# Conditioned transformer block with modulated normalisation, masked attention and feed-forward

A Trainium2 kernel in raw Bass, and a series of changes to it. Each change is traced through the code, then its result is given.

The kernel runs a transformer block whose normalised activations are scaled and shifted by values computed from `cond`, and whose two residual branches are gated the same way. Operands are split into a rounded high part and a low remainder, so each projection is a sum of float32r products accumulated in PSUM. Attention is a software pipeline over 32 heads: PE forms scores of head n, transposed scores of head n - 1 and weighted values of head n - 2, while ACT takes exponentials, DVE and Pool form the low parts in `pt_lo`, and SP moves the `q_st` and `k_st` stacks. Buffers such as `pt`, `csum` and `mneg` have two slots chosen by head parity. Semaphore counts that grow by a fixed amount per head, such as `max_used` by 8 and `exp_done` by 5, order the engines.

## The inputs

The reference program's inputs, by name, type and shape:

~~~text
x: float32 [2, 1024, 288]
cond_1152: float32 [2, 288]
L0_cond_Wq: float32 [288, 288]
L0_cond_Wk: float32 [288, 288]
L0_cond_Wv: float32 [288, 288]
L0_cond_Wp: float32 [288, 288]
L0_cond_bp: float32 [288]
L0_cond_W1: float32 [288, 1152]
L0_cond_b1: float32 [1152]
L0_cond_W2: float32 [1152, 288]
L0_cond_b2: float32 [288]
L0_cond_Wa: float32 [288, 1728]
L0_cond_ba: float32 [1728]
~~~

## The kernel

This version passes the check below. Parts that the changes do not touch are left out, as marked.

~~~python
import numpy as np
import concourse.bass as bass
from concourse import mybir
def conditioned_transformer_block(nc, x, cond, Wq, Wk, Wv, Wp, bp, W1, b1, W2, b2, Wa, ba, out):
    f32, f32r, bf16, f16 = mybir.dt.float32, mybir.dt.float32r, mybir.dt.bfloat16, mybir.dt.float16
    ALU, ACT, AX = mybir.AluOpType, mybir.ActivationFunctionType, mybir.AxisListType
    B, L, D = x.shape
    P = nc.NUM_PARTITIONS
    H = 16
    HD = D // H
    F = W1.shape[1]
    EPS = 1e-6
    SCALE = 1.0 / float(np.sqrt(HD))
    NEG = -1e30
    TILES = B * L // P
    TQ = L // P
    CHUNK = 512
    CT = CHUNK // P
    FULL = D // P
    REM = D - FULL * P
    XC = D + 2 * REM
    RR = 3 * REM
    RB = RR + 2
    MF = F // P
    QKP = [P, P, P, P, 2 * D - 4 * P]
    QK_RUNS = [[(max(a, lo) - a, min(a + rows, hi) - max(a, lo), w, max(a, lo) - lo)
                for w, (lo, hi) in enumerate(((0, D), (D, 2 * D))) if max(a, lo) < min(a + rows, hi)]
               for a, rows in zip(range(0, 5 * P, P), QKP)]
    HEADS = B * H
    SR = 3 * HD
    SM = SR + 2
    VP = HD + 1
    KC = 96
    NK = D // KC
    GROUPS = [[0], [1, 7], [2, 6], [3, 5], [4]]
    GW = [sum(L - P * kt for kt in g) for g in GROUPS]
    GOFF = [sum(GW[:g]) for g in range(len(GROUPS))]
    NG = len(GROUPS)
    PCOLS = sum(GW)
    KOFF = {}
    for g, kts in enumerate(GROUPS):
        at = GOFF[g]
        for kt in kts:
            KOFF[kt] = at
            at += L - P * kt
    ORDER = [7, 3, 6, 2, 5, 1, 4, 0]
    GROUP_OF = {kt: g for g, kts in enumerate(GROUPS) for kt in kts}
    VECTOR_LOS, POOL_LOS = [1, 3], [0, 2, 4]
    qk_dram = nc.dram_tensor("qk_scratch", [2, 2, B * D, L], f32).ap()
    cursor = [nc.sbuf_base + 63 & ~63]
    def place(name, shape, dt, at=None):
        size = int(np.prod(shape[1:])) * (2 if dt in (bf16, f16) else 4)
        where = cursor[0] if at is None else at[0]
        t = nc.alloc_sbuf_tensor_at(name, shape, dt, offset=where)
        (cursor if at is None else at)[0] = where + (size + 31 & ~31)
        return t
    x_sb = place("x_sb", [P, TILES, D], f32)
    ctx_at = [cursor[0]]
    ctx_sb = place("ctx_sb", [P, TQ, B, D], f32)
    gate = place("gate", [P, B, 2, D], f32)
    modv = place("modv", [P, B, 3, 4], f32)
    mod_now = place("mod_now", [P, 3, 4], f32)
    stats = place("stats", [P, TILES, 6], f32)
    lnv = place("lnv", [P, 6, TILES], f32)
    xn = place("xn", [P, 2, CT, XC], f32)
    y = place("y", [P, 2, 3, CHUNK], f32)
    xh = place("xh", [P, 2, FULL, CHUNK], f32r)
    xl = place("xl", [P, 2, FULL, CHUNK], f32r)
# ... lines 69 to 79 left out
    a1 = [area]
    wqkv_h = place("wqkv_h", [P, FULL, 3 * D], f32r, a1)
    wqkv_l = place("wqkv_l", [P, FULL, 3 * D], f32r, a1)
    wqkv_r = place("wqkv_r", [P, 3 * D], f32r, a1)
    raw = place("raw", [P, 3, 4 * D], f32, a1)
    qk_st = place("qk_st", [P, 5, 2, CHUNK], f32r, a1)
# ... lines 86 to 118 left out
    with ExitStack() as ctx:
        ps = ctx.enter_context(nc.psum_tensor("ps", [P, 8, 512], f32))
        def sem(name):
            return ctx.enter_context(nc.semaphore(name))
# ... lines 123 to 130 left out
        ln_step, std_ready, mod_copied, xn_ready, t_ready, y_ready, xh_ready, xl_ready, xt_used = (sem(n) for n in (
            "ln_step", "std_ready", "mod_copied", "xn_ready", "t_ready", "y_ready", "xh_ready", "xl_ready", "xt_used"))
        qk_ready, qk_hi, qk_evac, v_ready, v_hi, v_evac, v_mid, v_split = (sem(n) for n in (
            "qk_ready", "qk_hi", "qk_evac", "v_ready", "v_hi", "v_evac", "v_mid", "v_split"))
        qk_out = [sem(f"qk_out{m}") for m in range(5)]
        stacks_in = [sem(f"stacks_in{r}") for r in range(4)]
# ... lines 137 to 146 left out
        def count(v):
            return max(v, 0) if isinstance(v, int) else v
# ... lines 149 to 154 left out
        Y_CREDIT, XL_CREDIT, XT_CREDIT, V_CREDIT, VS_CREDIT = 3, 6, 2, CT, 2
        WP_CREDIT, RES_CREDIT, H_CREDIT, HS_CREDIT, W2_CREDIT = CT, 2, 3, 3, 2
        def v_part(j, par, t):
            return lambda i: v_sb[:, bass.ds(H * j, H), CT * par + t, i * VP:i * VP + HD]
        def lo_part(engine, n, r, g):
            cols = slice(GOFF[g], GOFF[g] + GW[g])
            w = pt[:, r % 2, cols]
            return engine.tensor_tensor(pt_lo[:, r % 2, cols], w, w.bitcast(bf16).rearrange("p (n e) -> p n e", e=2)[:, :, 1],
                                        ALU.subtract)
        wp_stage = raw[:, :, 3 * D:4 * D]
        def stack(tensor, r):
            return tensor[64 * (r % 2):64 * (r % 2) + SM, r // 2, :]
        def load_weight(eng, dst, src, signal):
            n = src.shape[1]
            eng.dma_start(dst[:, 0:FULL, 0:n], src[0:FULL * P, :].rearrange("(k p) n -> p k n", p=P)).then_inc(signal, 16)
            for i in range(3):
                eng.dma_start(dst[i * REM:(i + 1) * REM, FULL, 0:n], src[FULL * P:D, :]).then_inc(signal, 16)
        def load_bias(eng, dst, src, signal):
            for i in range(2):
                eng.dma_start(dst[i:i + 1, :], src.rearrange("(a n) -> a n", a=1)).then_inc(signal, 16)
        @block.sync
        def _(sp):
# ... lines 177 to 193 left out
            def load_stacks(n, r):
                q, k = stack(q_st, r).bitcast(f32), stack(k_st, r).bitcast(f32)
                for part, (qe, ke) in enumerate(((0, 0), (1, 0), (0, 1))):
                    to = slice(part * HD, (part + 1) * HD)
                    sp.dma_start(q[to, :], qk_dram[qe, 0, bass.ds(n * HD, HD), :]).then_inc(stacks_in[r], 16)
                    sp.dma_start(k[to, :], qk_dram[ke, 1, bass.ds(n * HD, HD), :]).then_inc(stacks_in[r], 16)
            def maximum_rows(n, r):
                sp.wait_ge(mt_used, n + 1)
                for e in range(2):
                    sp.dma_start(stack(q_st, r)[SR + e:SR + e + 1, :].bitcast(f32),
                                 m_t[0:TQ, r % 2, e, :].bitcast(f32)).then_inc(m_rows[r], 16)
# ... lines 205 to 209 left out
            def sp_head(n, r):
                if not isinstance(n, int) or 1 <= n <= HEADS:
                    maximum_rows(n - 1, (r - 1) % 4)
                if not isinstance(n, int) or n + 2 < HEADS:
                    sp.wait_ge(st_ready, count(NG * (n - 1)))
                    load_stacks(n + 2, (r + 2) % 4)
# ... lines 216 to 223 left out
            load_weight(sp, raw1, W1, w1_in)
            load_bias(sp, raw1[RR:RB, FULL, :], b1, w1_in)
            sp.dma_start(raw2[:, :, :], W2.rearrange("(m p) n -> p m n", p=P)).then_inc(w2_in, 16)
            load_bias(sp, raw2b[RR:RB, :], b2, w2_in)
            with sp.Fori(0, B) as j:
                for par in range(2):
# ... lines 230 to 234 left out
        def _(pool):
            made = [0]
            def then_made(instruction):
                made[0] += 1
                instruction.then_inc(pool_made, 1)
# ... lines 240 to 253 left out
            def split_weight(hi_done, split, dst_h, dst_l, dst_r, src, n):
                pool.wait_ge(hi_done, 2)
                for k in range(FULL):
                    nc.gpsimd.tensor_tensor(dst_l[:, k, :], src[:, k, 0:n], dst_h[:, k, :].bitcast(f32), ALU.subtract).then_inc(split, 1)
                pool.wait_ge(split, FULL)
                nc.gpsimd.tensor_tensor(dst_r[REM:2 * REM, :], src[REM:2 * REM, FULL, 0:n],
                                        dst_r[REM:2 * REM, :].bitcast(f32), ALU.subtract).then_inc(split, 1)
                pool.wait_ge(split, FULL + 1)
            def lo_of_transposed(cc, par):
                for k in range(3):
                    pool.wait_ge(xh_ready, 3 * cc + k + 1)
                    if k < FULL:
                        nc.gpsimd.tensor_tensor(xl[:, par, k, :], y[:, par, k, :], xh[:, par, k, :].bitcast(f32),
                                                ALU.subtract).then_inc(xl_ready, 1)
                    else:
                        rows = slice(2 * REM, RR)
                        pool.wait_ge(xl_ready, 3 * cc + k + XL_CREDIT)
                        nc.gpsimd.tensor_tensor(xr[rows, par, :], y[rows, par, k, :], xr[rows, par, :].bitcast(f32),
                                                ALU.subtract).then_inc(xl_ready, 1)
                pool.wait_ge(xl_ready, 3 * (cc + 1) + XL_CREDIT)
            split_weight(wqkv_hi, wqkv_split, wqkv_h, wqkv_l, wqkv_r, raw, 3 * D)
            with pool.Fori(0, B) as j:
                for par in range(2):
                    lo_of_transposed(2 * j + par, par)
                for par in range(2):
                    for t in range(CT):
                        n = CT * (2 * j + par) + t
                        dst = v_part(j, par, t)
                        pool.wait_ge(v_evac, n + 1 + V_CREDIT)
                        nc.gpsimd.tensor_copy(dst(1), v_res[:, t % 2, :].rearrange("p (h d) -> p h d", h=H)).then_inc(v_mid, 1)
                        pool.wait_ge(v_mid, n + 1)
                        nc.gpsimd.tensor_tensor(dst(2), v_res[:, t % 2, :].rearrange("p (h d) -> p h d", h=H), dst(1),
                                                ALU.subtract).then_inc(v_split, 1)
            split_weight(wp_hi, wp_split, wp_h, wp_l, wp_r, wp_stage, D)
            def pool_lo(n, r, g):
                pool.wait_ge(exp_done, NG * n + g + 1)
                lo_part(nc.gpsimd, n, r, g).then_inc(lo_pool, 1)
            def pool_head(n, r):
                if not isinstance(n, int) or 2 <= n <= HEADS + 1:
                    pool_lo(n - 2, (r - 2) % 4, 4)
                if not isinstance(n, int) or 3 <= n <= HEADS + 2:
                    m, par = n - 3, (r - 3) % 2
                    pool.wait_ge(rden_ready, m + 1)
                    nc.gpsimd.tensor_tensor(
                        ctx_sb[:, :, :, :].rearrange("p i b d -> p i (b d)")[:, :, bass.ds(m * HD, HD)],
                        csum[:, par, :, 0:HD], rden[:, par, :].unsqueeze(2).to_broadcast([P, TQ, HD]), ALU.mult).then_inc(ctx_ready, 1)
                if not isinstance(n, int) or 1 <= n <= HEADS:
                    for g in (0, 2):
                        pool_lo(n - 1, (r - 1) % 4, g)
            for n in range(4):
                pool_head(n, n)
            with pool.Fori(1, HEADS // 4) as j:
                for r in range(4):
                    pool_head(4 * j + r, r)
            for n in range(HEADS, HEADS + 3):
                pool_head(n, n % 4)
            with pool.Fori(0, B) as j:
                for par in range(2):
                    lo_of_transposed(4 + 2 * j + par, par)
                for par in range(2):
                    for t in range(CT):
                        pool.wait_ge(res1_ready, CT * (2 * j + par) + t + 1 + WP_CREDIT)
                        xt = x_sb[:, bass.ds(TQ * j + CT * par + t, 1), :]
                        nc.gpsimd.tensor_tensor(xt, xt, res[:, t % 2:t % 2 + 1, :], ALU.add).then_inc(x2_ready, 1)
            split_weight(w1_hi, w1_split, w1_h, w1_l, w1_r, raw1, F)
            pool.wait_ge(w2_hi, 1)
            nc.gpsimd.tensor_tensor(w2_l[:, :, :], raw2[:, :, :], w2_h[:, :, :].bitcast(f32), ALU.subtract).then_inc(w2_split, 1)
            with pool.Fori(0, B) as j:
                for par in range(2):
                    lo_of_transposed(8 + 2 * j + par, par)
                for par in range(2):
                    c = 2 * j + par
                    for m in range(MF):
                        pool.wait_ge(hh_ready, MF * c + m + 1)
                        nc.gpsimd.tensor_tensor(h_l[:, m, :], hs[:, m % 3, :], h_h[:, m, :].bitcast(f32),
                                                ALU.subtract).then_inc(hl_ready, 1)
# ... lines 330 to 334 left out
        def _(act):
# ... lines 336 to 338 left out
            def round_weight(loaded, value, hi_done, dst_h, dst_r, src, n, rows):
                act.wait_ge(loaded, value)
                nc.scalar.activation(dst_h[:, :, :], src[:, 0:FULL, 0:n], ACT.Copy).then_inc(hi_done, 1)
                nc.scalar.activation(dst_r[0:rows, :], src[0:rows, FULL, 0:n], ACT.Copy).then_inc(hi_done, 1)
            def standard_deviation(value):
                act.wait_ge(ln_step, value)
                nc.scalar.activation(lnv[:, 4, :], lnv[:, 3, :], ACT.Sqrt).then_inc(std_ready, 1)
            def hi_of_transposed(cc, par):
                act.wait_ge(xt_used, cc - 2 + 1 + XT_CREDIT)
                for k in range(3):
                    act.wait_ge(y_ready, 3 * cc + k + 1 + Y_CREDIT)
                    if k < FULL:
                        nc.scalar.activation(xh[:, par, k, :], y[:, par, k, :], ACT.Copy).then_inc(xh_ready, 1)
                    else:
                        nc.scalar.activation(xr[0:RR, par, :], y[0:RR, par, k, :], ACT.Copy).then_inc(xh_ready, 1)
            round_weight(wqkv_in, 12 * 16, wqkv_hi, wqkv_h, wqkv_r, raw, 3 * D, RR)
            standard_deviation(TILES + 7)
            with act.Fori(0, B) as j:
                for par in range(2):
                    hi_of_transposed(2 * j + par, par)
                for par in range(2):
                    c = 2 * j + par
                    for m, rows in enumerate(QKP):
                        act.wait_ge(qk_out[m], 16 * len(QK_RUNS[m]) * c)
                        act.wait_ge(qk_ready, 5 * c + m + 1)
                        nc.scalar.activation(qk_st[0:rows, m, 0, :], ps[0:rows, 3 + m, :], ACT.Copy).then_inc(qk_hi, 1)
                    for t in range(CT):
                        act.wait_ge(v_ready, CT * c + t + 1)
                        nc.scalar.activation(v_part(j, par, t)(0), ps[:, 3 + t, 0:D].rearrange("p (h d) -> p h d", h=H),
                                             ACT.Copy).then_inc(v_hi, 1)
            round_weight(wp_in, 6 * 16, wp_hi, wp_h, wp_r, wp_stage, D, RB)
            def act_head(n, r):
                if isinstance(n, int) and not 1 <= n <= HEADS:
                    return
                m, par = n - 1, (r - 1) % 2
                act.wait_ge(pv_ready, count(m - 1))
                for g in range(NG):
                    act.wait_ge(st_ready, NG * m + g + 1)
                    nc.scalar.activation(pt[:, par, GOFF[g]:GOFF[g] + GW[g]],
                                         st_slot[((r - 1) % 4 + g) % 2][:, 0:GW[g]], ACT.Exp, scale=SCALE).then_inc(exp_done, 1)
# ... lines 379 to 396 left out
            nc.scalar.activation(w2_h[:, :, :], raw2[:, :, :], ACT.Copy).then_inc(w2_hi, 1)
            nc.scalar.activation(w2_r[RR:RB, :], raw2b[RR:RB, :], ACT.Copy).then_inc(w2_hi, 1)
            standard_deviation(TILES + 8 + TILES + 7)
            with act.Fori(0, B) as j:
                for par in range(2):
                    hi_of_transposed(8 + 2 * j + par, par)
                for par in range(2):
                    c = 2 * j + par
                    for m in range(MF):
                        act.wait_ge(w1_ready, MF * c + m + 1)
                        act.wait_ge(hl_ready, MF * c + m - 3 + 1 + HS_CREDIT)
                        nc.scalar.activation(hs[:, m % 3, :], ps[:, 3 + m % 3, :], ACT.Silu).then_inc(h_ready, 1)
        @block.vector
        def _(dve):
# ... lines 411 to 415 left out
            nc.vector.memset(minus1[:].bitcast(f32), -1.0)
            nc.vector.memset(xr[RR:RB, :, :].bitcast(f32), -1.0).then_inc(cond_rows, 1)
            def statistics(tiles_ready, done):
                for t in range(TILES):
# ... lines 420 to 435 left out
            def normalized_rows(j, par):
                for t in range(CT):
                    tile = TQ * j + CT * par + t
                    mean, rstd = lnv[:, 0, bass.ds(tile, 1)], lnv[:, 5, bass.ds(tile, 1)]
                    nc.vector.tensor_scalar(xn[:, par, t:t + 1, 0:D], x_sb[:, bass.ds(tile, 1), :], mean, rstd,
                                            ALU.subtract, ALU.mult).then_inc(xn_ready, 1)
                    nc.vector.tensor_scalar(xn[:, par, t, D:XC].rearrange("p (e c) -> p e c", e=2),
                                            x_sb[:, bass.ds(tile, 1), FULL * P:D].to_broadcast([P, 2, REM]), mean, rstd,
                                            ALU.subtract, ALU.mult).then_inc(xn_ready, 1)
            def transposed(cc, par, kind):
                for k in range(3):
                    rows = slice(0, P) if k < FULL else slice(0, RR)
                    dve.wait_ge(t_ready, 3 * cc + k + 1)
                    dve.wait_ge(xl_ready, 3 * (cc - 2) + k + 1 + XL_CREDIT)
                    if kind is None:
                        nc.vector.tensor_copy(y[rows, par, k, :], ps[rows, k, :]).then_inc(y_ready, 1)
                    else:
                        nc.vector.tensor_scalar(y[rows, par, k, :], ps[rows, k, :], mod_now[rows, k, kind + 1:kind + 2],
                                                mod_now[rows, k, kind:kind + 1], ALU.mult, ALU.add).then_inc(y_ready, 1)
            def modulation_of(j, value):
                nc.vector.tensor_copy(mod_now[:, 0:FULL, :], modv[:, bass.ds(j, 1), 0:FULL, :].rearrange("p a k g -> p (a k) g")).then_inc(mod_copied, 1)
                nc.vector.tensor_copy(mod_now[0:RR, FULL:3, :], modv[0:RR, bass.ds(j, 1), FULL:3, :].rearrange("p a k g -> p (a k) g")).then_inc(mod_copied, 1)
                dve.wait_ge(mod_copied, value)
            def bias_rows(hi_done, dst_r, src):
                dve.wait_ge(hi_done, 2)
                nc.vector.scalar_tensor_tensor(dst_r[RR:RB, :], dst_r[RR:RB, :].bitcast(f32), ident[RR:RB, RR + 1:RR + 2],
                                               src[RR:RB, ...], ALU.mult, ALU.subtract).then_inc(bias_split, 1)
            statistics(lambda t: dve.wait_ge(x_in[t // CT], 16), 0)
            dve.wait_ge(silu_c, 1)
            dve.wait_ge(cond_rows, 2)
            for k in range(NK):
                rows = KC + 1 if k == 0 else KC
                nc.vector.tensor_copy(sc_b[0:rows, k, :, :], sc_t[0:rows, k, :].unsqueeze(2).to_broadcast([rows, B, P])).then_inc(silu_c, 1)
            dve.wait_ge(mod_mm, 1)
            mod_ps = ps[:, 0, 0:12 * B].rearrange("p (k g b) -> p k g b", k=3, g=4)
            for b in range(B):
                for rows, ks in ((slice(0, P), slice(0, FULL)), (slice(0, RR), slice(FULL, 3))):
                    nc.vector.tensor_copy(modv[rows, b, ks, 0::2], mod_ps[rows, ks, 0::2, b]).then_inc(mod_ready, 1)
                    nc.vector.tensor_scalar(modv[rows, b, ks, 1::2], mod_ps[rows, ks, 1::2, b], 1.0, None, ALU.add).then_inc(mod_ready, 1)
# ... lines 475 to 480 left out
            with dve.Fori(0, B) as j:
# ... lines 482 to 486 left out
                for par in range(2):
                    c = 2 * j + par
                    for m, rows in enumerate(QKP):
                        dve.wait_ge(qk_hi, 5 * c + m + 1)
                        nc.vector.tensor_tensor(qk_st[0:rows, m, 1, :], ps[0:rows, 3 + m, :], qk_st[0:rows, m, 0, :].bitcast(f32),
                                                ALU.subtract).then_inc(qk_evac, 1)
                    for t in range(CT):
                        dve.wait_ge(v_hi, CT * c + t + 1)
                        dve.wait_ge(v_split, CT * c + t - 2 + 1 + VS_CREDIT + 1)
                        nc.vector.tensor_tensor(v_res[:, t % 2, :].rearrange("p (h d) -> p h d", h=H),
                                                ps[:, 3 + t, 0:D].rearrange("p (h d) -> p h d", h=H), v_part(j, par, t)(0),
                                                ALU.subtract).then_inc(v_evac, 1)
            dve.wait_ge(gate_mm, 1)
            for b in range(B):
                for i in range(2):
                    nc.vector.tensor_copy(gate[:, b, i, :], ps[:, 2 * b + i, 0:D]).then_inc(gate_ready, 1)
            bias_rows(wp_hi, wp_r, wp_stage[:, FULL, :])
            for m in range(5):
# ... lines 505 to 508 left out
            nc.vector.memset(q_st[:].bitcast(f32), 1.0)
            nc.vector.memset(k_st[:].bitcast(f32), 1.0).then_inc(ones_ready, 1)
            def split_maximum(n, r):
                dve.wait_ge(mt_ready, n + 1)
                nc.vector.tensor_copy(m_t[0:TQ, r % 2, 0, :], slot1[0:TQ, 0:P]).then_inc(mt_hi, 1)
                dve.wait_ge(mt_hi, n + 1)
                nc.vector.tensor_tensor(m_t[0:TQ, r % 2, 1, :], slot1[0:TQ, 0:P], m_t[0:TQ, r % 2, 0, :].bitcast(f32),
                                        ALU.subtract).then_inc(mt_used, 1)
            def vector_lo(n, r, g):
                dve.wait_ge(exp_done, NG * n + g + 1)
                lo_part(nc.vector, n, r, g).then_inc(lo_vector, 1)
            def sums(n, r):
                dve.wait_ge(pv_ready, n + 1)
                dve.wait_ge(ctx_ready, count(n - 1))
                nc.vector.tensor_reduce(csum[:, r % 2, :, :], pv.rearrange("p i (e d) -> p i d e", e=3), axis=AX.X,
                                        op=ALU.add).then_inc(pv_used, 1)
                dve.wait_ge(pv_used, n + 1)
                nc.vector.reciprocal(rden[:, r % 2, :], csum[:, r % 2, :, HD]).then_inc(rden_ready, 1)
            def dve_head(n, r):
                fixed = isinstance(n, int)
                for s, i in enumerate(ORDER):
                    if not fixed or n < HEADS:
                        dve.wait_ge(max_ready, TQ * n + s + 1)
                        src = (slot2 if s % 2 == 0 else slot1)[:, 0:(i + 1) * P]
                        nc.vector.tensor_reduce(mneg[:, r % 2, i:i + 1], src, axis=AX.X, op=ALU.max, negate=True).then_inc(max_used, 1)
                    if s == 0 and (not fixed or 1 <= n <= HEADS):
                        split_maximum(n - 1, (r - 1) % 4)
                    if s == 1 and (not fixed or 2 <= n <= HEADS + 1):
                        vector_lo(n - 2, (r - 2) % 4, 3)
                    if s == 2 and (not fixed or 3 <= n <= HEADS + 2):
                        sums(n - 3, (r - 3) % 4)
                    if s == 6 and (not fixed or 1 <= n <= HEADS):
                        vector_lo(n - 1, (r - 1) % 4, 1)
            for n in range(4):
                dve_head(n, n)
            with dve.Fori(1, HEADS // 4) as j:
                for r in range(4):
                    dve_head(4 * j + r, r)
            for n in range(HEADS, HEADS + 3):
                dve_head(n, n % 4)
            with dve.Fori(0, B) as j:
                for par in range(2):
                    transposed(4 + 2 * j + par, par, None)
                for par in range(2):
                    for t in range(CT):
                        n = CT * (2 * j + par) + t
                        dve.wait_ge(wp_ready, n + 1)
                        dve.wait_ge(x2_ready, n - 2 + 1 + RES_CREDIT)
                        nc.vector.tensor_tensor(res[:, t % 2:t % 2 + 1, :], ps[:, 3 + t:4 + t, 0:D],
                                                gate[:, bass.ds(j, 1), 0, :], ALU.mult).then_inc(res1_ready, 1)
            bias_rows(w1_hi, w1_r, raw1[:, FULL, :])
            dve.wait_ge(w2_hi, 2)
            bias_rows(w2_hi, w2_r, raw2b)
            statistics(lambda t: dve.wait_ge(x2_ready, t + 1 + RES_CREDIT), TILES + 8)
            with dve.Fori(0, B) as j:
                modulation_of(j, 2 * B + 2 * (j + 1))
                for par in range(2):
                    normalized_rows(j, par)
                for par in range(2):
                    transposed(8 + 2 * j + par, par, 2)
                for par in range(2):
# ... lines 570 to 574 left out
                    for t in range(CT):
                        n = CT * c + t
                        dve.wait_ge(w2_ready, n + 1)
                        dve.wait_ge(x3_ready, n - 2 + 1 + RES_CREDIT)
                        nc.vector.tensor_tensor(res[:, t % 2:t % 2 + 1, :], ps[:, 6 + t % 2:7 + t % 2, 0:D],
                                                gate[:, bass.ds(j, 1), 1, :], ALU.mult).then_inc(res2_ready, 1)
        @block.tensor
        def _(pe):
# ... lines 583 to 586 left out
            for k in range(3):
                for g, group in enumerate((0, 1, 3, 4)):
                    at = (k * 4 + g) * B
                    for p0, cols in ([(0, P)] if k < FULL else [(i * REM, REM) for i in range(3)]):
                        for kk in range(NK):
                            rows = KC + 1 if kk == 0 else KC
                            last = mm(ps[p0:p0 + cols, 0, at:at + B], wa_sb[0:rows, kk, group * D + k * P:group * D + k * P + cols],
                                      sc_t[0:rows, kk, :], start=kk == 0, stop=kk == NK - 1)
            last.then_inc(mod_mm, 1)
            def transposes(cc, par, kind_wait):
                pe.wait_ge(xn_ready, 2 * CT * (cc + 1))
                for k in range(3):
                    cols = slice(k * P, (k + 1) * P) if k < FULL else slice(FULL * P, XC)
                    rows = P if k < FULL else RR
                    pe.wait_ge(y_ready, 3 * (cc - 1) + k + 1 + Y_CREDIT)
                    for t in range(CT):
                        last = nc.tensor.transpose(ps[0:rows, k, t * P:(t + 1) * P], xn[:, par, t, cols], ident[:])
                    last.then_inc(t_ready, 1)
            def products(out_ap, terms):
                for i, (lhs, rhs) in enumerate(terms):
                    last = mm(out_ap, lhs, rhs, start=i == 0, stop=i == len(terms) - 1)
                return last
            def weights_first(out_ap, wh, wl, wr, cols, par, rows):
                return products(out_ap, [(w, a) for k in range(FULL) for w, a in (
                    (wh[:, k, cols], xh[:, par, k, :]), (wl[:, k, cols], xh[:, par, k, :]), (wh[:, k, cols], xl[:, par, k, :]))]
                    + [(wr[0:rows, cols], xr[0:rows, par, :])])
            def tokens_first(out_ap, wh, wl, wr, cols, par, t, rows):
                tok = slice(t * P, (t + 1) * P)
                return products(out_ap, [(a, w) for k in range(FULL) for a, w in (
                    (xh[:, par, k, tok], wh[:, k, cols]), (xh[:, par, k, tok], wl[:, k, cols]), (xl[:, par, k, tok], wh[:, k, cols]))]
                    + [(xr[0:rows, par, tok], wr[0:rows, cols])])
            pe.wait_ge(consts_made, 1)
            pe.wait_ge(mod_ready, 8)
            with pe.Fori(0, B) as j:
                for par in range(2):
                    transposes(2 * j + par, par, None)
                for par in range(2):
                    c = 2 * j + par
                    pe.wait_ge(wqkv_split, FULL + 1)
                    pe.wait_ge(xl_ready, 3 * (c + 1) + XL_CREDIT)
                    for m, rows in enumerate(QKP):
                        if m < CT:
                            pe.wait_ge(v_evac, CT * (c - 1) + m + 1 + V_CREDIT)
                        else:
                            pe.wait_ge(qk_evac, 5 * c)
                        weights_first(ps[:, 3 + m, :], wqkv_h, wqkv_l, wqkv_r, slice(m * P, (m + 1) * P), par, RR).then_inc(qk_ready, 1)
                    for t in range(CT):
                        pe.wait_ge(qk_evac, 5 * c + t + 1)
                        last = tokens_first(ps[:, 3 + t, 0:D], wqkv_h, wqkv_l, wqkv_r, slice(2 * D, 3 * D), par, t, RR)
                        last.then_inc(v_ready, 1)
                    pe.wait_ge(v_ready, CT * (c + 1))
                    pe.sem_inc(xt_used, 1)
            pe.wait_ge(silu_c, 1 + NK)
            pe.wait_ge(y_ready, 3 * 4 + Y_CREDIT)
            pe.wait_ge(v_evac, TILES + V_CREDIT)
            for b in range(B):
                for i, group in enumerate((2, 5)):
                    for kk in range(NK):
                        rows = KC + 1 if kk == 0 else KC
                        last = mm(ps[:, 2 * b + i, 0:D], sc_b[0:rows, kk, b, :], wa_sb[0:rows, kk, group * D:(group + 1) * D],
                                  start=kk == 0, stop=kk == NK - 1)
            last.then_inc(gate_mm, 1)
            pe.wait_ge(gate_ready, 4)
            pe.wait_ge(qk_evac, 20)
            pe.wait_ge(v_split, TILES + 1 + VS_CREDIT)
            def pe_head(n, r):
                fixed = isinstance(n, int)
                q, k = stack(q_st, r), stack(k_st, r)
                for s, i in enumerate(ORDER):
                    if not fixed or n < HEADS:
                        if s == 0:
                            pe.wait_ge(stacks_in[r], 6 * 16 * (n // 4 + 1))
                        pe.wait_ge(max_used, count(TQ * n + s - 1))
                        if s == 1:
                            pe.wait_ge(mt_used, n)
                        slot = slot2 if s % 2 == 0 else slot1
                        for c0 in range(0, (i + 1) * P, CHUNK):
                            c1 = min(c0 + CHUNK, (i + 1) * P)
                            mm(slot[:, c0:c1], q[0:SR, i * P:(i + 1) * P], k[0:SR, c0:c1], start=True, stop=c1 < (i + 1) * P)
                        mm(slot[:, i * P:(i + 1) * P], ident_b[:], mask[:], start=False, stop=True).then_inc(max_ready, 1)
                    if s == 0 and (not fixed or 1 <= n <= HEADS):
                        pe.wait_ge(max_used, TQ * n)
                        nc.tensor.transpose(slot1[:, 0:P], mneg[:, (r - 1) % 2, :], ident[:]).then_inc(mt_ready, 1)
                    if 3 <= s and (not fixed or 1 <= n <= HEADS):
                        transposed_scores(n - 1, (r - 1) % 4, s - 3)
                    if 2 <= s and (not fixed or 2 <= n <= HEADS + 1):
                        for i2 in ([0, 1, 2] if s == 2 else [s] if s < 7 else [7]):
                            weighted_values(n - 2, (r - 2) % 4, i2)
            def transposed_scores(n, r, g):
                q, k = stack(q_st, r), stack(k_st, r)
                slot = st_slot[(r + g) % 2]
                if g == 0:
                    pe.wait_ge(m_rows[r], 2 * 16 * (n // 4 + 1))
                pe.wait_ge(exp_done, count(NG * n + g - 1))
                for kt in GROUPS[g]:
                    at = KOFF[kt] - GOFF[g]
                    c0 = 0
                    while c0 < L - P * kt:
                        c1 = min((at + c0) // CHUNK * CHUNK + CHUNK - at, L - P * kt)
                        mm(slot[:, at + c0:at + c1], k[:, kt * P:(kt + 1) * P], q[:, kt * P + c0:kt * P + c1],
                           start=(at + c0) % CHUNK == 0, stop=c0 > 0, skip_group_check=True)
                        c0 = c1
                    last = mm(slot[:, at:at + P], ident_b[:], mask_t[:], start=False, stop=True, skip_group_check=True)
                last.then_inc(st_ready, 1)
            def weighted_values(n, r, i):
                if i == 0:
                    pe.wait_ge(pv_used, n)
                for signal, groups in ((lo_vector, VECTOR_LOS), (lo_pool, POOL_LOS)):
                    done = max([groups.index(GROUP_OF[kt]) + 1 for kt in range(i + 1) if GROUP_OF[kt] in groups], default=0)
                    if done:
                        pe.wait_ge(signal, len(groups) * n + done)
                for kt in range(i + 1):
                    cols = slice(KOFF[kt] + (i - kt) * P, KOFF[kt] + (i - kt + 1) * P)
                    v = v_sb[:, bass.ds(n, 1), kt, :]
                    hi = pt[:, r % 2, cols].bitcast(bf16).rearrange("p (n e) -> p n e", e=2)[:, :, 1]
                    mm(pv[:, i:i + 1, :], hi, v, start=kt == 0, stop=False)
                    last = mm(pv[:, i:i + 1, :], pt_lo[:, r % 2, cols], v, start=False, stop=kt == i)
                if i == TQ - 1:
                    last.then_inc(pv_ready, 1)
# ... lines 706 to 716 left out
            with pe.Fori(0, B) as j:
                for par in range(2):
                    transposes(4 + 2 * j + par, par, None)
                for par in range(2):
                    c = 2 * j + par
                    pe.wait_ge(xl_ready, 3 * (4 + c + 1) + XL_CREDIT)
                    for t in range(CT):
                        pe.wait_ge(res1_ready, CT * (c - 1) + t + 1 + WP_CREDIT)
                        last = tokens_first(ps[:, 3 + t, 0:D], wp_h, wp_l, wp_r, slice(0, D), par, t, RB)
                        last.then_inc(wp_ready, 1)
                    pe.wait_ge(wp_ready, CT * (c + 1))
# ... lines 728 to 733 left out
            with pe.Fori(0, B) as j:
                for par in range(2):
                    transposes(8 + 2 * j + par, par, None)
                for par in range(2):
                    c = 2 * j + par
                    pe.wait_ge(xl_ready, 3 * (8 + c + 1) + XL_CREDIT)
                    for m in range(MF):
                        pe.wait_ge(h_ready, MF * c + m - 3 + 1 + H_CREDIT)
                        last = weights_first(ps[:, 3 + m % 3, :], w1_h, w1_l, w1_r, slice(m * P, (m + 1) * P), par, RB)
                        last.then_inc(w1_ready, 1)
                    pe.wait_ge(w1_ready, MF * (c + 1))
                    pe.sem_inc(xt_used, 1)
                    for t in range(CT):
                        n = CT * c + t
                        tok = slice(t * P, (t + 1) * P)
                        pe.wait_ge(res2_ready, n - 2 + 1 + W2_CREDIT)
                        pe.wait_ge(hl_ready, MF * (c + 1) + HS_CREDIT)
                        products(ps[:, 6 + t % 2, 0:D], [(a, w) for m in range(MF) for a, w in (
                            (h_h[:, m, tok], w2_h[:, m, :]), (h_h[:, m, tok], w2_l[:, m, :]), (h_l[:, m, tok], w2_h[:, m, :]))]
                            + [(minus1[RR:RB, :], w2_r[RR:RB, :])]).then_inc(w2_ready, 1)
_INPUTS = ["x", "cond_1152", "L0_cond_Wq", "L0_cond_Wk", "L0_cond_Wv", "L0_cond_Wp", "L0_cond_bp", "L0_cond_W1",
           "L0_cond_b1", "L0_cond_W2", "L0_cond_b2", "L0_cond_Wa", "L0_cond_ba"]
def kernel(**inputs):
# ... lines 757 to 760 left out
    for name in _INPUTS:
        a = np.ascontiguousarray(inputs[name])
        arrays[f"in_{name}"] = a
        args.append(nc.dram_tensor(f"in_{name}", a.shape, mybir.dt.from_np(a.dtype), kind="ExternalInput").ap())
    out = nc.dram_tensor("out", arrays["in_x"].shape, mybir.dt.float32, kind="ExternalOutput").ap()
# ... lines 766 to 769 left out
~~~

## The check

Each version is built for the chip and then run in the instruction-level simulator with its race detector on. The run must end, and the outputs must be finite and agree with the reference within bounds. A version can fail by a data race (a PSUM bank conflict among them), a semaphore race, a deadlock, NaN or inf, wrong values, a read of memory that it has not written, or a refusal by the build. The simulator fills memory that was never written with NaN and refuses most reads of bytes that still belong to an earlier tile.

## Change 1, to the kernel above

~~~diff
--- before.py
+++ after.py
@@ -44,6 +44,8 @@
             KOFF[kt] = at
             at += L - P * kt
     ORDER = [7, 3, 6, 2, 5, 1, 4, 0]
+    VALUES_AT = [[0, 1, 2, 3], [4, 5], [6], [7], [], [], [], []]
+    SCORES_T_AT = {2: 0, 3: 1, 4: 2, 5: 3, 6: 4}
     GROUP_OF = {kt: g for g, kts in enumerate(GROUPS) for kt in kts}
     VECTOR_LOS, POOL_LOS = [1, 3], [0, 2, 4]
     qk_dram = nc.dram_tensor("qk_scratch", [2, 2, B * D, L], f32).ap()
@@ -291,21 +293,22 @@
             def pool_head(n, r):
                 if not isinstance(n, int) or 2 <= n <= HEADS + 1:
                     pool_lo(n - 2, (r - 2) % 4, 4)
-                if not isinstance(n, int) or 3 <= n <= HEADS + 2:
-                    m, par = n - 3, (r - 3) % 2
+                if not isinstance(n, int) or 1 <= n <= HEADS:
+                    pool_lo(n - 1, (r - 1) % 4, 0)
+                if not isinstance(n, int) or 2 <= n <= HEADS + 1:
+                    m, par = n - 2, (r - 2) % 2
                     pool.wait_ge(rden_ready, m + 1)
                     nc.gpsimd.tensor_tensor(
                         ctx_sb[:, :, :, :].rearrange("p i b d -> p i (b d)")[:, :, bass.ds(m * HD, HD)],
                         csum[:, par, :, 0:HD], rden[:, par, :].unsqueeze(2).to_broadcast([P, TQ, HD]), ALU.mult).then_inc(ctx_ready, 1)
                 if not isinstance(n, int) or 1 <= n <= HEADS:
-                    for g in (0, 2):
-                        pool_lo(n - 1, (r - 1) % 4, g)
+                    pool_lo(n - 1, (r - 1) % 4, 2)
             for n in range(4):
                 pool_head(n, n)
             with pool.Fori(1, HEADS // 4) as j:
                 for r in range(4):
                     pool_head(4 * j + r, r)
-            for n in range(HEADS, HEADS + 3):
+            for n in range(HEADS, HEADS + 2):
                 pool_head(n, n % 4)
             with pool.Fori(0, B) as j:
                 for par in range(2):
@@ -527,24 +530,24 @@
             def dve_head(n, r):
                 fixed = isinstance(n, int)
                 for s, i in enumerate(ORDER):
+                    if s == 0 and (not fixed or 1 <= n <= HEADS):
+                        split_maximum(n - 1, (r - 1) % 4)
                     if not fixed or n < HEADS:
                         dve.wait_ge(max_ready, TQ * n + s + 1)
                         src = (slot2 if s % 2 == 0 else slot1)[:, 0:(i + 1) * P]
                         nc.vector.tensor_reduce(mneg[:, r % 2, i:i + 1], src, axis=AX.X, op=ALU.max, negate=True).then_inc(max_used, 1)
-                    if s == 0 and (not fixed or 1 <= n <= HEADS):
-                        split_maximum(n - 1, (r - 1) % 4)
-                    if s == 1 and (not fixed or 2 <= n <= HEADS + 1):
+                    if s == 0 and (not fixed or 2 <= n <= HEADS + 1):
                         vector_lo(n - 2, (r - 2) % 4, 3)
-                    if s == 2 and (not fixed or 3 <= n <= HEADS + 2):
-                        sums(n - 3, (r - 3) % 4)
-                    if s == 6 and (not fixed or 1 <= n <= HEADS):
+                    if s == 5 and (not fixed or 2 <= n <= HEADS + 1):
+                        sums(n - 2, (r - 2) % 4)
+                    if s == 5 and (not fixed or 1 <= n <= HEADS):
                         vector_lo(n - 1, (r - 1) % 4, 1)
             for n in range(4):
                 dve_head(n, n)
             with dve.Fori(1, HEADS // 4) as j:
                 for r in range(4):
                     dve_head(4 * j + r, r)
-            for n in range(HEADS, HEADS + 3):
+            for n in range(HEADS, HEADS + 2):
                 dve_head(n, n % 4)
             with dve.Fori(0, B) as j:
                 for par in range(2):
@@ -652,8 +655,10 @@
             def pe_head(n, r):
                 fixed = isinstance(n, int)
                 q, k = stack(q_st, r), stack(k_st, r)
+                scores, maxima = not fixed or n < HEADS, not fixed or 1 <= n <= HEADS
+                values = not fixed or 2 <= n <= HEADS + 1
                 for s, i in enumerate(ORDER):
-                    if not fixed or n < HEADS:
+                    if scores:
                         if s == 0:
                             pe.wait_ge(stacks_in[r], 6 * 16 * (n // 4 + 1))
                         pe.wait_ge(max_used, count(TQ * n + s - 1))
@@ -664,14 +669,14 @@
                             c1 = min(c0 + CHUNK, (i + 1) * P)
                             mm(slot[:, c0:c1], q[0:SR, i * P:(i + 1) * P], k[0:SR, c0:c1], start=True, stop=c1 < (i + 1) * P)
                         mm(slot[:, i * P:(i + 1) * P], ident_b[:], mask[:], start=False, stop=True).then_inc(max_ready, 1)
-                    if s == 0 and (not fixed or 1 <= n <= HEADS):
+                    if s == 0 and maxima:
                         pe.wait_ge(max_used, TQ * n)
                         nc.tensor.transpose(slot1[:, 0:P], mneg[:, (r - 1) % 2, :], ident[:]).then_inc(mt_ready, 1)
-                    if 3 <= s and (not fixed or 1 <= n <= HEADS):
-                        transposed_scores(n - 1, (r - 1) % 4, s - 3)
-                    if 2 <= s and (not fixed or 2 <= n <= HEADS + 1):
-                        for i2 in ([0, 1, 2] if s == 2 else [s] if s < 7 else [7]):
-                            weighted_values(n - 2, (r - 2) % 4, i2)
+                    if values:
+                        for tile in VALUES_AT[s]:
+                            weighted_values(n - 2, (r - 2) % 4, tile)
+                    if maxima and s in SCORES_T_AT:
+                        transposed_scores(n - 1, (r - 1) % 4, SCORES_T_AT[s])
             def transposed_scores(n, r, g):
                 q, k = stack(q_st, r), stack(k_st, r)
                 slot = st_slot[(r + g) % 2]
~~~

The change moves `weighted_values`, `transposed_scores`, `split_maximum`, `vector_lo`, `sums` and the `ctx_sb` multiply to other places in a head, and shortens the DVE and Pool loops by one head. Two things are to be checked: whether each `pv_ready` that `sums(n - 2)` awaits is reachable from work issued before it, and whether `split_maximum` can finish before the step-0 reduction increments `max_used`.

`VALUES_AT[3]` puts tile 7 of head n - 2, which raises `pv_ready` to n - 1, at PE's step 3 of head n. DVE's step 5 first reduces after `max_ready` of 8n + 6, which PE signals two steps after those values. The values need five low parts. Groups 0 and 2 come from `pool_head(n - 1)`, group 4 opens `pool_head(n)`, group 1 is DVE's step 5 of head n - 1, and group 3 its step 0 of head n. Their scores were issued in PE's head n - 1. Pool's multiply between groups 0 and 2 awaits `rden_ready` of n - 2, from `sums(n - 3)` one head earlier. Both shortened loops stop at n = 33 and so handle head 31, the last of 32.

`split_maximum(n - 1, (r - 1) % 4)` awaits `mt_ready` of n. PE issues that transpose after `pe.wait_ge(max_used, TQ * n)`, which counts only the 8n reductions of earlier heads. The split then raises `mt_used` to n, which releases PE's step 1 and SP's `maximum_rows`. PE first awaits `max_used` for a reduction of head n at step 2, with 8n + 1, and DVE issues it right after the split, ahead of the group 3 part that tile 3 awaits at PE's step 0.

Verdict: it passes the check.

Result: the version passed the check.

## Change 2, on top of change 1

~~~diff
--- before.py
+++ after.py
@@ -293,10 +293,8 @@
             def pool_head(n, r):
                 if not isinstance(n, int) or 2 <= n <= HEADS + 1:
                     pool_lo(n - 2, (r - 2) % 4, 4)
-                if not isinstance(n, int) or 1 <= n <= HEADS:
-                    pool_lo(n - 1, (r - 1) % 4, 0)
-                if not isinstance(n, int) or 2 <= n <= HEADS + 1:
-                    m, par = n - 2, (r - 2) % 2
+                if not isinstance(n, int) or 3 <= n <= HEADS + 2:
+                    m, par = n - 3, (r - 3) % 2
                     pool.wait_ge(rden_ready, m + 1)
                     nc.gpsimd.tensor_tensor(
                         ctx_sb[:, :, :, :].rearrange("p i b d -> p i (b d)")[:, :, bass.ds(m * HD, HD)],
~~~

The change removes the `pool_lo` call for group 0 from `pool_head` and has the `ctx_sb` multiply handle head `n - 3` in place of `n - 2`. Two things are to be checked: whether `lo_pool` still reaches every count that `weighted_values` awaits, and whether the Pool loop's range still gives every head its `ctx_sb` columns and `ctx_ready` increment.

`POOL_LOS` assigns Pool groups 0, 2 and 4, and `weighted_values` awaits `len(groups) * n + done` with three counts per head. After the diff `pool_head` calls `pool_lo` for groups 4 and 2 only, while DVE calls `vector_lo` for 3 and 1. In `pe_head(2)`, `VALUES_AT[0]` starts with tile 0 of head 0, which awaits `lo_pool` of 1. `pool_head(1)` supplies that 1 from group 2. PE passes and multiplies `pt_lo[:, r % 2, cols]` with `KOFF[0]` = 0, columns 0 to 127 of group 0, which no low part has filled. In this matmul, unwritten bytes and bytes still owned by an earlier tile both fail the check.

A circle waits one step later: tile 4 at step 1 awaits 3, Pool's third count is group 2 of head 1, and PE issues those scores only at step 4. The read at step 0 precedes it.

The Pool loop still ends at n = 33, so `m = n - 3` stops at 30. Head 31 loses its `ctx_sb` columns, and `ctx_ready` ends at 31. This third fault belongs to the drain, long after head 0's read.

Verdict: it reads memory that it has not written, or goes out of bounds.

Result: the version read memory that it had not written, or went out of bounds.

~~~text
RuntimeError: Attempt to read data for sbuf tensor pt_lo_80 (id: 37) accessed memory that's potentially conflicting with
  - qk_st_74 (line 56, 
~~~

## Change 3, on top of change 1

~~~diff
--- before.py
+++ after.py
@@ -669,14 +669,14 @@
                             c1 = min(c0 + CHUNK, (i + 1) * P)
                             mm(slot[:, c0:c1], q[0:SR, i * P:(i + 1) * P], k[0:SR, c0:c1], start=True, stop=c1 < (i + 1) * P)
                         mm(slot[:, i * P:(i + 1) * P], ident_b[:], mask[:], start=False, stop=True).then_inc(max_ready, 1)
-                    if s == 0 and maxima:
+                    if s == 0 and (not fixed or 1 <= n <= HEADS):
                         pe.wait_ge(max_used, TQ * n)
                         nc.tensor.transpose(slot1[:, 0:P], mneg[:, (r - 1) % 2, :], ident[:]).then_inc(mt_ready, 1)
-                    if values:
-                        for tile in VALUES_AT[s]:
-                            weighted_values(n - 2, (r - 2) % 4, tile)
-                    if maxima and s in SCORES_T_AT:
-                        transposed_scores(n - 1, (r - 1) % 4, SCORES_T_AT[s])
+                    if 3 <= s and (not fixed or 1 <= n <= HEADS):
+                        transposed_scores(n - 1, (r - 1) % 4, s - 3)
+                    if 2 <= s and (not fixed or 2 <= n <= HEADS + 1):
+                        for i2 in ([0, 1, 2] if s == 2 else [s] if s < 7 else [7]):
+                            weighted_values(n - 2, (r - 2) % 4, i2)
             def transposed_scores(n, r, g):
                 q, k = stack(q_st, r), stack(k_st, r)
                 slot = st_slot[(r + g) % 2]
~~~

The change puts `transposed_scores` back at steps 3 to 7 and `weighted_values` at steps 2 to 7 of `pe_head`, leaving the DVE and Pool schedules as they are. Two things are to be checked: whether PE can reach the `pv_ready` increment at step 7 while DVE waits in `sums` at step 5, and whether `vector_lo` and `pool_lo` supply each tile's `pt_lo` without a circular wait.

Step 7 of PE's head n ends with tile 7 of head n - 2, which raises `pv_ready` to n - 1. The scores of that step await `max_used` of `TQ * n + 6`, six reductions of the head. DVE issues the sixth at its step 5 before it enters `sums(n - 2, (r - 2) % 4)`, so the count is there while DVE waits. `transposed_scores` for group 4 awaits `exp_done` of 5(n - 1) + 3; ACT's exponentials for head n - 1 need `pv_ready` of n - 2, from PE's previous head, and for that count `st_ready` of groups 0 to 2, from PE's steps 3 to 5. PE therefore reaches the increment.

PE's first demand for low parts is at step 2. `lo_vector` gets 2(n - 2) + 1 in DVE's head n - 1 and 2(n - 2) + 2 at step 0 of head n, ahead of `sums`. `lo_pool` gets its first two counts for head n - 2 in `pool_head(n - 1)` and the third at the start of `pool_head(n)`. The multiply among them awaits `rden_ready` of n - 2, from `sums(n - 3)`, whose `pv_ready` came at step 7 of PE's head n - 1. Each wait points to earlier work, so no circle forms.

Verdict: it passes the check.

Result: the version passed the check.

## Change 4, to the kernel above

~~~diff
--- before.py
+++ after.py
@@ -629,7 +629,7 @@
                             pe.wait_ge(v_evac, CT * (c - 1) + m + 1 + V_CREDIT)
                         else:
                             pe.wait_ge(qk_evac, 5 * c)
-                        weights_first(ps[:, 3 + m, :], wqkv_h, wqkv_l, wqkv_r, slice(m * P, (m + 1) * P), par, RR).then_inc(qk_ready, 1)
+                        weights_first(ps[0:rows, 3 + m, :], wqkv_h, wqkv_l, wqkv_r, slice(m * P, m * P + rows), par, RR).then_inc(qk_ready, 1)
                     for t in range(CT):
                         pe.wait_ge(qk_evac, 5 * c + t + 1)
                         last = tokens_first(ps[:, 3 + t, 0:D], wqkv_h, wqkv_l, wqkv_r, slice(2 * D, 3 * D), par, t, RR)
~~~

The change limits each query/key product to `rows` output partitions of its `ps` bank and to the matching `rows` weight columns, where it used `P` for both. Two things are to be checked: whether every reader of those products before `qk_evac` stays within `0:rows`, and whether later users of bank 7 write its remaining partitions, with the right accumulate state, before reading them.

`QKP` holds P four times and then `2 * D - 4 * P`, so only m = 4 changes, in bank 7. ACT reads `ps[0:rows, 3 + m, :]` into `qk_st`, and DVE subtracts from the same `ps[0:rows, 3 + m, :]` before it raises `qk_evac`. Both readers stay within the rows now written. The stationary slice `slice(m * P, m * P + rows)` has as many columns as the output has partitions, in all seven terms. The dropped columns lay beyond `2 * D`, in the value weights, and `tokens_first` computes those separately.

The value products use banks 3 to 6, so the next chunk's m = 4 product is bank 7's next user, with the same rows and a starting matmul. Attention writes its slots on all 128 partitions, with `start=True` on the first score matmul of each chunk, and `pv` has `start=kt == 0`. The second feed-forward product writes `ps[:, 6 + t % 2, 0:D]` in full and starts at its first term. The Trainium skill's PSUM page says a starting matmul clears the bits of its bank over the quadrants it writes and overwrites its outputs. Nothing left in the upper partitions enters a sum.

Verdict: it passes the check.

Result: the version passed the check.
